# Moving the layernorm normalise step from GpSimd to the Vector engine, and adding unfused nops after some register-valued waits, in a raw Bass pre-LN two-layer GAT kernel

A Trainium2 kernel in raw Bass, reviewed for correctness before it was run.

## The reference

~~~python
import numpy as np
import jax
import jax.numpy as jnp
def _softmax(x, axis=-1):
    return jax.nn.softmax(x, axis=axis)
def _gelu(x):
    return jax.nn.gelu(x, approximate=True)
def _silu(x):
    return jax.nn.silu(x)
def _sigmoid(x):
    return jax.nn.sigmoid(x)
def _layernorm(x, axis=-1, eps=1e-05):
    m = jnp.mean(x, axis=axis, keepdims=True)
    v = jnp.var(x, axis=axis, keepdims=True)
    return (x - m) / jnp.sqrt(v + eps)
def _scatter_add(tgt, idx, src, axis=0):
    return tgt.at[idx].add(src)
def _segment_sum(src, seg, n):
    return jax.ops.segment_sum(src, seg, n)
kernel_name = 'mk_adj_preln_d1_adj_r2_118941'
def setup_inputs(seed: int=0):
    np.random.seed(seed)
    _w = jnp.asarray
    def _rec_inputs():
        import jax
        import jax.numpy as jnp
        _gk = jax.random.key(seed)
        x = -1.394e-06 + 0.9999 * jax.random.normal(jax.random.fold_in(_gk, 1), (64, 128, 256), jnp.float32)
        _w = (1.0 + jnp.arange(128, dtype=jnp.float32)) ** (-0.5)
        _w = _w / _w.mean()
        _pij = jnp.clip(0.03125 * _w[:, None] * _w[None, :], 0.0, 1.0)
        _a = jax.random.uniform(jax.random.fold_in(_gk, 2), (64, 128, 128)) < _pij
        adj = _a.astype(jnp.int32)
        return (x, adj)
    x, adj = _rec_inputs()
    def _L0_gnn_setup():
        import jax, jax.numpy as jnp
        import numpy as np
        NEG_INF = -1000000000.0
        NEG_SLOPE = 0.2
        def gat_layer(x, mask, W, a_src, a_dst, bias, concat):
            B, N, _ = x.shape
            H, F = a_src.shape
            xl = (x @ W).reshape(B, N, H, F)
            asrc = jnp.einsum('bnhf,hf->bnh', xl, a_src)
            adst = jnp.einsum('bnhf,hf->bnh', xl, a_dst)
            e = jax.nn.leaky_relu(asrc[:, :, None, :] + adst[:, None, :, :], NEG_SLOPE)
            e = jnp.where(mask[..., None], e, NEG_INF)
            attn = jax.nn.softmax(e, axis=1)
            out = jnp.einsum('bsdh,bshf->bdhf', attn, xl)
            if concat:
                out = out.reshape(B, N, H * F)
            else:
                out = out.mean(axis=2)
            return out + bias
        key = jax.random.key(seed)
        ks = jax.random.split(key, 10)
        B, N, Din, Fh, H, Dout = (8, 512, 256, 128, 4, 256)
        s = 0.05
        return {'adj': jax.random.randint(ks[0], (B, N, N), 0, 2, dtype=jnp.int32), 'x': jax.random.normal(ks[1], (B, N, Din), dtype=jnp.float32), 'W1': jax.random.normal(ks[2], (Din, H * Fh), dtype=jnp.float32) * s, 'att_src1': jax.random.normal(ks[3], (H, Fh), dtype=jnp.float32) * s, 'att_dst1': jax.random.normal(ks[4], (H, Fh), dtype=jnp.float32) * s, 'b1': jax.random.normal(ks[5], (H * Fh,), dtype=jnp.float32) * s, 'W2': jax.random.normal(ks[6], (H * Fh, Dout), dtype=jnp.float32) * s, 'att_src2': jax.random.normal(ks[7], (1, Dout), dtype=jnp.float32) * s, 'att_dst2': jax.random.normal(ks[8], (1, Dout), dtype=jnp.float32) * s, 'b2': jax.random.normal(ks[9], (Dout,), dtype=jnp.float32) * s}
    _L0_gnn_all = _L0_gnn_setup()
    _L0_gnn_in = {k: v for k, v in _L0_gnn_all.items() if k in ('W1', 'att_src1', 'att_dst1', 'b1', 'W2', 'att_src2', 'att_dst2', 'b2')}
    del _L0_gnn_all
    return {'x': x, 'adj': adj, 'L0_gnn_W1': _L0_gnn_in['W1'], 'L0_gnn_att_src1': _L0_gnn_in['att_src1'], 'L0_gnn_att_dst1': _L0_gnn_in['att_dst1'], 'L0_gnn_b1': _L0_gnn_in['b1'], 'L0_gnn_W2': _L0_gnn_in['W2'], 'L0_gnn_att_src2': _L0_gnn_in['att_src2'], 'L0_gnn_att_dst2': _L0_gnn_in['att_dst2'], 'L0_gnn_b2': _L0_gnn_in['b2']}
def reference(x, adj, L0_gnn_W1, L0_gnn_att_src1, L0_gnn_att_dst1, L0_gnn_b1, L0_gnn_W2, L0_gnn_att_src2, L0_gnn_att_dst2, L0_gnn_b2):
    import jax
    import jax.numpy as jnp
    def _L0_gnn_ref(adj, x, W1, att_src1, att_dst1, b1, W2, att_src2, att_dst2, b2):
        import jax, jax.numpy as jnp
        import numpy as np
        NEG_INF = -1000000000.0
        NEG_SLOPE = 0.2
        def gat_layer(x, mask, W, a_src, a_dst, bias, concat):
            B, N, _ = x.shape
            H, F = a_src.shape
            xl = (x @ W).reshape(B, N, H, F)
            asrc = jnp.einsum('bnhf,hf->bnh', xl, a_src)
            adst = jnp.einsum('bnhf,hf->bnh', xl, a_dst)
            e = jax.nn.leaky_relu(asrc[:, :, None, :] + adst[:, None, :, :], NEG_SLOPE)
            e = jnp.where(mask[..., None], e, NEG_INF)
            attn = jax.nn.softmax(e, axis=1)
            out = jnp.einsum('bsdh,bshf->bdhf', attn, xl)
            if concat:
                out = out.reshape(B, N, H * F)
            else:
                out = out.mean(axis=2)
            return out + bias
        B, N, _ = adj.shape
        mask = (adj > 0) | jnp.eye(N, dtype=bool)[None]
        h = jax.nn.elu(gat_layer(x, mask, W1, att_src1, att_dst1, b1, concat=True))
        h = gat_layer(h, mask, W2, att_src2, att_dst2, b2, concat=False)
        return h
    h = jnp.maximum(_layernorm(x, axis=-1), 0.0)
    x = x + _L0_gnn_ref(adj, h, L0_gnn_W1, L0_gnn_att_src1, L0_gnn_att_dst1, L0_gnn_b1, L0_gnn_W2, L0_gnn_att_src2, L0_gnn_att_dst2, L0_gnn_b2)
    return x
_drawn_inputs = setup_inputs
def setup_inputs(seed=0):
    import zlib
    import numpy as np
    out = dict(_drawn_inputs(seed))
    spreads = {}
    factors = {'L0_gnn_att_src1': 3.286,
     'L0_gnn_att_dst1': 8.0,
     'L0_gnn_att_src2': 4.494,
     'L0_gnn_att_dst2': 8.0}
    for name, (base, spread) in spreads.items():
        noise = np.random.default_rng([zlib.crc32(name.encode()), seed]).standard_normal(out[name].shape)
        drawn = base * np.exp(spread * noise) if base else spread * noise
        out[name] = jnp.asarray(drawn.astype(out[name].dtype))
    for name, factor in factors.items():
        out[name] = (out[name] * factor).astype(out[name].dtype)
    return out
~~~

## The kernel before

This version passed the check below.

~~~python
import concourse.bass as bass
from concourse import mybir
from contextlib import ExitStack
def preln_gat_residual_kernel(nc: bass.Bass, x, adj, W1, att_src1, att_dst1, b1, W2, att_src2, att_dst2, b2, out):
    fp32, bf16, i32 = mybir.dt.float32, mybir.dt.bfloat16, mybir.dt.int32
    ALU = mybir.AluOpType
    ACT = mybir.ActivationFunctionType
    AX = mybir.AxisListType
    NB, N, D = x.shape
    H, F = att_src1.shape
    DO = W2.shape[1]
    G = 4
    NG = NB // G
    KC = D // 128
    HALF = H // 2
    XW = HALF * F + H
    YW = DO + 2
    U = G * N
    NR = 24
    NEG = -float(2 ** 60)
    SLOPE = 0.2
    EPS = 1e-5
    assert H == G and N == 128 and F == 128 and D == 256 and DO == D
    ctx = ExitStack()
    with ctx:
        def sb(name, shape, dt=fp32):
            return ctx.enter_context(nc.sbuf_tensor(name, shape, dt))
        def pb(name, shape, dt=fp32):
            return ctx.enter_context(nc.psum_tensor(name, shape, dt))
        def sem(name):
            return ctx.enter_context(nc.semaphore(name))
        ident = sb("ident", [128, 128])
        ident_bf = sb("ident_bf", [128, 128], bf16)
        off_diag_neg = sb("off_diag_neg", [128, 128])
        pick_src = sb("pick_src", [NR, 4, 128], bf16)
        pick_dst = sb("pick_dst", [NR, 4, 128], bf16)
        pick_bias = sb("pick_bias", [68, H, N], bf16)
        w1 = sb("w1", [128, KC, 2, XW])
        w2 = sb("w2", [128, H, YW])
        a1_all = sb("a1_all", [128, 2, H, F])
        a2_all = sb("a2_all", [128, 2, DO])
        w_prod = sb("w_prod", [128, 2, 4, 256])
        b1_raw = sb("b1_raw", [68, F])
        b1_res = sb("b1_res", [68, 2, F])
        b1_part = sb("b1_part", [68, 3, F], bf16)
        b1_rows = sb("b1_rows", [68, F], bf16)
        b2_all = sb("b2_all", [128, DO])
        minus_half = sb("minus_half", [128, G])
        xs = sb("xs", [128, NB * D])
        adj_raw = sb("adj_raw", [128, 2, G, N], i32)
        neg_mask = sb("neg_mask", [128, 2, G, N], bf16)
        stats = sb("stats", [128, G, 6])
        mean_var = sb("mean_var", [128, 2, G, 2])
        var_eps = sb("var_eps", [128, G])
        rstd = sb("rstd", [128, 2, G])
        neg_mean = sb("neg_mean", [128, 2, G])
        hn = sb("hn", [128, 2, D])
        hT = sb("hT", [128, 2, KC, N])
        xl = sb("xl", [128, 4, 2, XW])
        cols_res = sb("cols_res", [128, 2, 2, 4])
        cols_part = sb("cols_part", [128, 2, 3, 2, 4], bf16)
        rows = sb("rows", [NR, 2, N], bf16)
        scaled = sb("scaled", [128, 2, U])
        z = sb("z", [128, 2, U])
        top = sb("top", [128, 2, 4])
        y = sb("y", [128, 2, U])
        e = sb("e", [128, 2, U])
        den = sb("den", [128, 2, 4])
        rden = sb("rden", [128, 2, 4])
        prob = sb("prob", [128, 2, U])
        probT = sb("probT", [128, 2, U])
        elu_exp = sb("elu_exp", [128, 2, U])
        elu_low = sb("elu_low", [128, 2, U])
        h1T = sb("h1T", [128, 2, U])
        xl2 = sb("xl2", [128, 2, G, YW])
        cols2_res = sb("cols2_res", [128, 2, 2, 4])
        cols2_part = sb("cols2_part", [128, 3, 2, 4], bf16)
        rows2 = sb("rows2", [NR, N], bf16)
        scaled2 = sb("scaled2", [128, U])
        z2 = sb("z2", [128, U])
        top2 = sb("top2", [128, 4])
        y2 = sb("y2", [128, U])
        e2 = sb("e2", [128, U])
        den2 = sb("den2", [128, 4])
        rden2 = sb("rden2", [128, 4])
        prob2 = sb("prob2", [128, U])
        prob2T = sb("prob2T", [128, U])
        result = sb("result", [128, 2, 2, DO])
        p_hT = pb("p_hT", [128, 512])
        p_xl = pb("p_xl", [128, 2, 512])
        p_score = pb("p_score", [128, 512])
        p_turn = pb("p_turn", [128, 512])
        p_o1 = pb("p_o1", [128, 512])
        p_xl2 = pb("p_xl2", [128, 512])
        p_o2 = pb("p_o2", [128, 512])
        p_rows = p_hT[:, 256:320].bitcast(bf16)
        p_rows2 = p_o2[:, 0:64].bitcast(bf16)
        S = {name: sem(name) for name in (
            "x_in0", "x_in1", "adj_in0", "adj_in1", "w1_in", "w2_in", "b1_in", "b2_in", "stored0", "stored1",
            "const_ready", "ident_ready", "pick_ready", "w1_prod", "w1_att", "w2_prod", "w2_att", "b1_step", "b1_ready",
            "stats_done", "mv_ready", "veps_done", "ln_ready", "hn_ready", "xb_ready", "mask_ready",
            "hT_done", "hT_ready", "xl_done", "xl_ready", "cols_step", "cols_ready", "rows_done", "rows_ready",
            "score_done", "scaled_ready", "z_ready", "top_ready", "y_ready", "e_ready", "den_done", "rden_ready",
            "prob_ready", "turn_done", "probT_ready", "o1_done", "eexp_ready", "elow_done", "h1T_ready",
            "xl2_done", "xl2_ready", "cols2_step", "cols2_ready", "rows2_done", "rows2_ready",
            "score2_done", "scaled2_ready", "z2_ready", "top2_ready", "y2_ready", "e2_ready", "den2_done",
            "rden2_ready", "prob2_ready", "turn2_done", "prob2T_ready", "o2_done", "result_ready")}
        def wait(eng, name, count):
            if not (isinstance(count, int) and count <= 0):
                eng.wait_ge(S[name], count)
        def graph(b):
            return not isinstance(b, int) or 0 <= b < NB
        def group(g):
            return not isinstance(g, int) or 0 <= g < NG
        def capped(v, top_value):
            return min(v, top_value) if isinstance(v, int) else v
        def per_slot(ap):
            return ap.unsqueeze(2).to_broadcast([128, 4, 128])
        def slots(ap):
            return ap.rearrange("p (a n) -> p a n", a=4)
        def run(eng, body):
            for i in (-1, 0, 1):
                body(i, i % 2, (i + 2) // 2 - 1)
            with eng.Fori(1, NG // 2 - 1) as r:
                body(2 * r, 0, r)
                body(2 * r + 1, 1, r)
            for i in range(NG - 2, NG + 2):
                body(i, i % 2, i // 2)
        block = ctx.enter_context(nc.Block())
        @block.sync
        def _(sp):
            def load_x(g, par):
                sp.dma_start(xs[:, bass.ds(g * G * D, G * D)].rearrange("p (b d) -> p b d", b=G),
                             x[bass.ds(g * G, G)].rearrange("b p d -> p b d")).then_inc(S[f"x_in{par}"], 16)
            def load_adj(g, par):
                sp.dma_start(adj_raw[:, par], adj[bass.ds(g * G, G)].rearrange("b s d -> s b d"))\
                  .then_inc(S[f"adj_in{par}"], 16)
            def body(i, par, r):
                if isinstance(i, int) and i == -1:
                    load_x(0, 0)
                    for c in range(KC):
                        for half in range(2):
                            sp.dma_start(w1[:, c, half, 0:HALF * F],
                                         W1[c * 128:(c + 1) * 128, half * HALF * F:(half + 1) * HALF * F])\
                              .then_inc(S["w1_in"], 16)
                    load_adj(0, 0)
                    load_x(1, 1)
                    load_adj(1, 1)
                    wait(sp, "b1_step", 1)
                    for p in range(3):
                        sp.dma_start(b1_raw[32 * p:32 * p + H, :], b1.rearrange("(h f) -> h f", h=H))\
                          .then_inc(S["b1_in"], 16)
                    sp.dma_start(w2[:, :, 0:DO], W2.rearrange("(h f) o -> f h o", h=H)).then_inc(S["w2_in"], 16)
                else:
                    if group(i + 2):
                        wait(sp, "stats_done", G * (i + 1))
                        load_x(i + 2, par)
                        wait(sp, "mask_ready", i + 1)
                        load_adj(i + 2, par)
                    j = i - 2
                    if group(j):
                        for pair in range(2):
                            wait(sp, "result_ready", 2 * j + pair + 1)
                            sp.dma_start(out[bass.ds(j * G + 2 * pair, 2)].rearrange("b p d -> p b d"),
                                         result[:, pair]).then_inc(S[f"stored{pair}"], 16)
            run(sp, body)
            wait(sp, "stored0", 16 * NG)
            wait(sp, "stored1", 16 * NG)
        @block.gpsimd
        def _(pool):
            count = {}
            def step(ins, name):
                count[name] = count.get(name, 0) + 1
                ins.then_inc(S[name], 1)
                pool.wait_ge(S[name], count[name])
            def setup():
                pool.memset(ident[:, :], 0.0).then_inc(S["const_ready"], 1)
                pool.memset(minus_half[:, :], -0.5).then_inc(S["const_ready"], 1)
                pool.memset(pick_src[:], 0.0).then_inc(S["const_ready"], 1)
                pool.memset(pick_dst[:], 0.0).then_inc(S["const_ready"], 1)
                pool.memset(pick_bias[:], 0.0).then_inc(S["const_ready"], 1)
                pool.memset(b1_rows[:], 0.0).then_inc(S["const_ready"], 1)
                pool.wait_ge(S["const_ready"], 6)
                pool.affine_select(out=ident[:, :], in_=ident[:, :], compare_op=ALU.not_equal, fill=1.0,
                                   base=0, pattern=[[-1, 128]], channel_multiplier=1).then_inc(S["ident_ready"], 1)
                pool.wait_ge(S["ident_ready"], 1)
                pool.tensor_copy(ident_bf[:, :], ident[:, :]).then_inc(S["ident_ready"], 1)
                pool.tensor_scalar(off_diag_neg[:, :], ident[:, :], -NEG, NEG, ALU.mult, ALU.add)\
                    .then_inc(S["ident_ready"], 1)
                n = 0
                for p in range(3):
                    for tile, first, per in ((pick_src, 0, 8), (pick_dst, 4, 8), (pick_bias, 0, 32)):
                        if n >= 3:
                            pool.wait_ge(S["pick_ready"], n - 2)
                        pool.affine_select(out=tile[:], in_=tile[:], compare_op=ALU.not_equal, fill=1.0,
                                           base=-(per * p + first), pattern=[[-1, 4], [0, 128]],
                                           channel_multiplier=1).then_inc(S["pick_ready"], 1)
                        n += 1
            def w1_products():
                pool.wait_ge(S["w1_in"], 16 * (2 * KC + 2))
                n = 0
                for c in range(KC):
                    for side in range(2):
                        if n >= 2:
                            pool.wait_ge(S["w1_att"], n - 1)
                        pool.tensor_tensor(w_prod[:, n % 2, 0:2, :], w1[:, c, :, 0:HALF * F],
                                           a1_all[:, side].rearrange("p (a b) f -> p a (b f)", a=2),
                                           ALU.mult).then_inc(S["w1_prod"], 1)
                        n += 1
            def w2_products():
                pool.wait_ge(S["w2_in"], 16 * 3)
                pool.wait_ge(S["w1_att"], 2 * KC)
                for side in range(2):
                    pool.tensor_tensor(w_prod[:, side], w2[:, :, 0:DO],
                                       a2_all[:, side].unsqueeze(1).to_broadcast([128, 4, DO]),
                                       ALU.mult).then_inc(S["w2_prod"], 1)
            def layernorm_terms(g, par):
                wait(pool, "mv_ready", G * (g + 1))
                wait(pool, "hn_ready", G * (g - 1))
                pool.tensor_scalar(var_eps[:, :], mean_var[:, par, :, 1], EPS, 0.0, ALU.add, ALU.add)\
                    .then_inc(S["veps_done"], 1)
                wait(pool, "veps_done", g + 1)
                pool.tensor_tensor(rstd[:, par], var_eps[:, :], minus_half[:, :], ALU.pow)\
                    .then_inc(S["ln_ready"], 1)
                pool.tensor_scalar(neg_mean[:, par], mean_var[:, par, :, 0], -1.0, 0.0, ALU.mult, ALU.add)\
                    .then_inc(S["ln_ready"], 1)
            def normalise_input(b, g, par, c):
                wait(pool, "ln_ready", 2 * (g + 1))
                wait(pool, "hT_done", b - 1)
                xb = xs[:, bass.ds(b * D, D)]
                pool.tensor_scalar(hn[:, c % 2], xb, neg_mean[:, par, c:c + 1], rstd[:, par, c:c + 1],
                                   ALU.add, ALU.mult).then_inc(S["hn_ready"], 1)
                if isinstance(b, int) and b == 0:
                    pool.wait_ge(S["b2_in"], 16)
                wait(pool, "hn_ready", b + 1)
                pool.tensor_tensor(xb, xb, b2_all[:, :], ALU.add).then_inc(S["xb_ready"], 1)
            def split(src, res, part, done, first, last_name):
                pool.tensor_copy(part[:, 0], src).then_inc(S[first], 1)
                wait(pool, first, done + 1)
                pool.tensor_tensor(res[:, 0], src, part[:, 0], ALU.subtract).then_inc(S[first], 1)
                wait(pool, first, done + 2)
                pool.tensor_copy(part[:, 1], res[:, 0]).then_inc(S[first], 1)
                wait(pool, first, done + 3)
                pool.tensor_tensor(part[:, 2], res[:, 0], part[:, 1], ALU.subtract).then_inc(S[last_name], 1)
            def subtract_top(dst, src, tops, name):
                pool.tensor_tensor(slots(dst), slots(src), per_slot(tops), ALU.subtract).then_inc(S[name], 1)
            def scale(dst, src, r, name):
                pool.tensor_tensor(slots(dst), slots(src), per_slot(r), ALU.mult).then_inc(S[name], 1)
            def body(i, par, r):
                if isinstance(i, int) and i == -1:
                    setup()
                    w1_products()
                for k in range(4):
                    t = 4 * i + k
                    j = i - 1
                    if k == 3 and group(j):
                        wait(pool, "xl2_ready", G * (j + 1))
                        wait(pool, "rows2_done", j)
                        split(xl2[:, 1 - par, :, DO:YW].rearrange("p b j -> p j b"), cols2_res[:], cols2_part[:],
                              3 * j, "cols2_step", "cols2_ready")
                    if graph(t - 1):
                        b = t - 1
                        wait(pool, "xl_ready", b + 1)
                        wait(pool, "rows_done", b - 1)
                        split(xl[:, (k - 1) % 4, :, HALF * F:XW], cols_res[:, 0:1].rearrange("p o a c -> p o a c"),
                              cols_part[:, (k - 1) % 2], 3 * b, "cols_step", "cols_ready")
                    if graph(t - 2):
                        b, q = t - 2, k % 2
                        wait(pool, "rden_ready", b + 1)
                        wait(pool, "turn_done", b - 1)
                        scale(prob[:, q], e[:, q], rden[:, q], "prob_ready")
                    if k == 0 and group(i - 2):
                        wait(pool, "rden2_ready", i - 1)
                        wait(pool, "turn2_done", i - 2)
                        scale(prob2[:, :], e2[:, :], rden2[:, :], "prob2_ready")
                    if k == 3 and group(i + 1):
                        layernorm_terms(i + 1, 1 - par)
                    if graph(t + 1):
                        c = (k + 1) % 4
                        g = i + (k + 1) // 4
                        normalise_input(t + 1, g, (par + (k + 1) // 4) % 2, c)
                    if graph(t - 1):
                        b, q = t - 1, (k - 1) % 2
                        wait(pool, "top_ready", b + 1)
                        wait(pool, "e_ready", b - 1)
                        subtract_top(y[:, q], z[:, q], top[:, q], "y_ready")
                    if k == 3 and group(j):
                        wait(pool, "top2_ready", j + 1)
                        wait(pool, "e2_ready", j)
                        subtract_top(y2[:, :], z2[:, :], top2[:, :], "y2_ready")
                if isinstance(i, int) and i == -1:
                    w2_products()
            run(pool, body)
        @block.scalar
        def _(act):
            for side, a in enumerate((att_src1, att_dst1)):
                act.dma_start(a1_all[:, side], a.partition_broadcast(128)).then_inc(S["w1_in"], 16)
            act.dma_start(b2_all[:, :], b2.partition_broadcast(128)).then_inc(S["b2_in"], 16)
            for side, a in enumerate((att_src2, att_dst2)):
                act.dma_start(a2_all[:, side], a.rearrange("a o -> (a o)").partition_broadcast(128))\
                   .then_inc(S["w2_in"], 16)
            def body(i, par, r):
                for k in range(4):
                    t = 4 * i + k
                    if graph(t):
                        wait(act, "hT_done", t + 1)
                        wait(act, "xl_done", t - 1)
                        act.activation(hT[:, k % 2], p_hT[:, 0:D].rearrange("p (c n) -> p c n", c=KC), ACT.Relu)\
                           .then_inc(S["hT_ready"], 1)
                    if k == 0 and group(i - 2):
                        wait(act, "y2_ready", i - 1)
                        wait(act, "prob2_ready", i - 2)
                        act.activation(e2[:, :], y2[:, :], ACT.Exp).then_inc(S["e2_ready"], 1)
                    if graph(t - 3):
                        b = t - 3
                        g = i + (k - 3) // 4
                        wait(act, "xl2_done", b + 1)
                        wait(act, "o2_done", 2 * (g - 1))
                        act.activation(xl2[:, (par + (k - 3) // 4) % 2, (k - 3) % 4, :], p_xl2[:, 0:YW], ACT.Copy)\
                           .then_inc(S["xl2_ready"], 1)
                    if graph(t - 1):
                        b, q = t - 1, (k - 1) % 2
                        wait(act, "rows_done", b + 1)
                        wait(act, "score_done", b - 1)
                        act.activation(rows[:, q], p_rows[0:NR, :], ACT.Copy).then_inc(S["rows_ready"], 1)
                    if k == 3 and group(i - 1):
                        wait(act, "rows2_done", i)
                        wait(act, "score2_done", i - 1)
                        act.activation(rows2[:, :], p_rows2[0:NR, :], ACT.Copy).then_inc(S["rows2_ready"], 1)
                    if graph(t - 2):
                        b, q = t - 2, k % 2
                        wait(act, "turn_done", b + 1)
                        wait(act, "o1_done", b - 1)
                        act.activation(probT[:, q], p_turn[:, :], ACT.Copy).then_inc(S["probT_ready"], 1)
                    if graph(t - 1):
                        b, q = t - 1, (k - 1) % 2
                        wait(act, "score_done", b + 1)
                        wait(act, "z_ready", b - 1)
                        act.activation(scaled[:, q], p_score[:, :], ACT.Copy, scale=SLOPE)\
                           .then_inc(S["scaled_ready"], 1)
                    if graph(t - 2):
                        b, q = t - 2, k % 2
                        wait(act, "o1_done", b + 1)
                        wait(act, "elow_done", b - 1)
                        act.activation(elu_exp[:, q], p_o1[:, :], ACT.Exp).then_inc(S["eexp_ready"], 1)
                    if graph(t):
                        wait(act, "xl_done", t + 1)
                        wait(act, "o1_done", t - 3)
                        act.activation(xl[:, k % 4], p_xl[:, :, 0:XW], ACT.Copy).then_inc(S["xl_ready"], 1)
                    if graph(t - 1):
                        b, q = t - 1, (k - 1) % 2
                        wait(act, "y_ready", b + 1)
                        wait(act, "prob_ready", b - 1)
                        act.activation(e[:, q], y[:, q], ACT.Exp).then_inc(S["e_ready"], 1)
                    if k == 3 and group(i - 1):
                        wait(act, "score2_done", i)
                        wait(act, "z2_ready", i - 1)
                        act.activation(scaled2[:, :], p_score[:, :], ACT.Copy, scale=SLOPE)\
                           .then_inc(S["scaled2_ready"], 1)
                    if k == 0 and group(i - 2):
                        wait(act, "turn2_done", i - 1)
                        wait(act, "o2_done", 2 * (i - 2))
                        act.activation(prob2T[:, :], p_turn[:, :], ACT.Copy).then_inc(S["prob2T_ready"], 1)
            run(act, body)
        @block.tensor
        def _(pe):
            def scores(bank_rows, mask_part, first_is_mask):
                if first_is_mask:
                    nc.tensor.matmul(p_score[:, :], mask_part, ident_bf[:, :].unsqueeze(1).to_broadcast([128, 4, 128]),
                                     start=True, stop=False)
                nc.tensor.matmul(p_score[:, :], bank_rows, pick_dst[:], start=not first_is_mask, stop=False)
                for a in range(4):
                    if not first_is_mask:
                        nc.tensor.matmul(p_score[:, a * 128:(a + 1) * 128], mask_part[:, a, :], ident_bf[:, :],
                                         start=False, stop=False)
                    mm = nc.tensor.matmul(p_score[:, a * 128:(a + 1) * 128], pick_src[:, a, :], bank_rows,
                                          start=False, stop=(a == 3))
                return mm
            def turn(src):
                for a in range(4):
                    mm = nc.tensor.transpose(p_turn[:, a * 128:(a + 1) * 128], src[:, a * 128:(a + 1) * 128], ident[:, :])
                return mm
            def body(i, par, r):
                if isinstance(i, int) and i == -1:
                    pe.wait_ge(S["ident_ready"], 3)
                    return
                for k in range(4):
                    t = 4 * i + k
                    if graph(t):
                        wait(pe, "hn_ready", t + 1)
                        wait(pe, "rows_ready", t - 1)
                        for c in range(KC):
                            mm = nc.tensor.transpose(p_hT[:, c * 128:(c + 1) * 128],
                                                     hn[:, k % 2, c * 128:(c + 1) * 128], ident[:, :])
                        mm.then_inc(S["hT_done"], 1)
                    if k in (1, 2) and group(i - 2):
                        j, pair = i - 2, k - 1
                        wait(pe, "prob2T_ready", j + 1)
                        wait(pe, "result_ready", 2 * j + pair)
                        for a in (2 * pair, 2 * pair + 1):
                            mm = nc.tensor.matmul(p_o2[:, (a % 2) * DO:(a % 2 + 1) * DO],
                                                  prob2T[:, a * 128:(a + 1) * 128], xl2[:, par, a, 0:DO],
                                                  start=True, stop=True)
                        mm.then_inc(S["o2_done"], 1)
                    if graph(t - 3):
                        b, q = t - 3, (k - 3) % 2
                        if isinstance(b, int) and b == 0:
                            pe.wait_ge(S["w2_att"], 2)
                        wait(pe, "h1T_ready", b + 1)
                        wait(pe, "xl2_ready", b)
                        for h in range(H):
                            mm = nc.tensor.matmul(p_xl2[:, 0:YW], h1T[:, q, h * 128:(h + 1) * 128], w2[:, h, :],
                                                  start=(h == 0), stop=(h == H - 1))
                        mm.then_inc(S["xl2_done"], 1)
                    if graph(t - 1):
                        b, q = t - 1, (k - 1) % 2
                        wait(pe, "cols_ready", b + 1)
                        wait(pe, "hT_ready", capped(t + 1, NB))
                        nc.tensor.transpose(p_rows[0:NR, :], cols_part[:, q].rearrange("p a b c -> p (a b c)"),
                                            ident_bf[:, :]).then_inc(S["rows_done"], 1)
                    if graph(t - 2):
                        b, q = t - 2, k % 2
                        wait(pe, "prob_ready", b + 1)
                        wait(pe, "probT_ready", b)
                        if k == 1 and group(i - 2):
                            wait(pe, "prob2T_ready", i - 1)
                        turn(prob[:, q]).then_inc(S["turn_done"], 1)
                    if k == 3 and group(i - 1):
                        wait(pe, "cols2_ready", i)
                        wait(pe, "result_ready", 2 * (i - 1))
                        nc.tensor.transpose(p_rows2[0:NR, :], cols2_part[:].rearrange("p a b c -> p (a b c)"),
                                            ident_bf[:, :]).then_inc(S["rows2_done"], 1)
                    if graph(t - 1):
                        b, q = t - 1, (k - 1) % 2
                        g = i + (k - 1) // 4
                        if isinstance(b, int) and b == 0:
                            pe.wait_ge(S["pick_ready"], 9)
                        wait(pe, "rows_ready", b + 1)
                        wait(pe, "mask_ready", g + 1)
                        wait(pe, "z_ready", b)
                        if k == 0 and group(i - 2):
                            wait(pe, "z2_ready", i - 1)
                        scores(rows[:, q], neg_mask[:, (par + (k - 1) // 4) % 2, (k - 1) % 4, :], True)\
                            .then_inc(S["score_done"], 1)
                    if graph(t - 2):
                        b, q = t - 2, k % 2
                        if isinstance(b, int) and b == 0:
                            pe.wait_ge(S["b1_ready"], 3)
                        wait(pe, "h1T_ready", b)
                        nc.tensor.matmul(p_o1[:, :], b1_rows[:, :], pick_bias[:], start=True, stop=False)
                        wait(pe, "probT_ready", b + 1)
                        wait(pe, "xl_ready", b + 1)
                        for h in range(H):
                            mm = nc.tensor.matmul(p_o1[:, h * 128:(h + 1) * 128],
                                                  xl[:, (k - 2) % 4, h // HALF, (h % HALF) * F:(h % HALF + 1) * F],
                                                  probT[:, q, h * 128:(h + 1) * 128], start=False, stop=(h == H - 1))
                        mm.then_inc(S["o1_done"], 1)
                    if graph(t):
                        if isinstance(t, int) and t == 0:
                            pe.wait_ge(S["w1_att"], 2 * KC)
                        wait(pe, "hT_ready", t + 1)
                        wait(pe, "xl_ready", t)
                        for half in range(2):
                            for c in range(KC):
                                mm = nc.tensor.matmul(p_xl[:, half, 0:XW], hT[:, k % 2, c, :], w1[:, c, half, :],
                                                      start=(c == 0), stop=(c == KC - 1))
                        mm.then_inc(S["xl_done"], 1)
                    if k == 3 and group(i - 1):
                        j = i - 1
                        wait(pe, "rows2_ready", j + 1)
                        wait(pe, "z_ready", capped(t, NB))
                        scores(rows2[:, :], neg_mask[:, 1 - par], False).then_inc(S["score2_done"], 1)
                    if k == 0 and group(i - 2):
                        wait(pe, "prob2_ready", i - 1)
                        wait(pe, "probT_ready", capped(t - 1, NB))
                        turn(prob2[:, :]).then_inc(S["turn2_done"], 1)
            run(pe, body)
        @block.vector
        def _(dve):
            def b1_parts():
                dve.wait_ge(S["b1_in"], 48)
                dve.tensor_copy(b1_part[:, 0], b1_raw[:, :]).then_inc(S["b1_step"], 1)
                dve.wait_ge(S["b1_step"], 2)
                dve.tensor_tensor(b1_res[:, 0], b1_raw[:, :], b1_part[:, 0], ALU.subtract).then_inc(S["b1_step"], 1)
                dve.wait_ge(S["b1_step"], 3)
                dve.tensor_copy(b1_part[:, 1], b1_res[:, 0]).then_inc(S["b1_step"], 1)
                dve.wait_ge(S["b1_step"], 4)
                dve.tensor_tensor(b1_part[:, 2], b1_res[:, 0], b1_part[:, 1], ALU.subtract).then_inc(S["b1_step"], 1)
                dve.wait_ge(S["b1_step"], 5)
                dve.wait_ge(S["const_ready"], 6)
                for p in range(3):
                    dve.tensor_copy(b1_rows[32 * p:32 * p + H, :], b1_part[32 * p:32 * p + H, p])\
                       .then_inc(S["b1_ready"], 1)
            def w1_columns():
                n = 0
                for c in range(KC):
                    for side in range(2):
                        dve.wait_ge(S["w1_prod"], n + 1)
                        dve.tensor_reduce(w1[:, c, side, HALF * F:XW],
                                          w_prod[:, n % 2, 0:2, :].rearrange("p a (b f) -> p (a b) f", f=F),
                                          AX.X, ALU.add).then_inc(S["w1_att"], 1)
                        n += 1
            def w2_columns():
                for side in range(2):
                    dve.wait_ge(S["w2_prod"], side + 1)
                    dve.tensor_reduce(w2[:, :, DO + side], w_prod[:, side], AX.X, ALU.add).then_inc(S["w2_att"], 1)
            def input_stats(b, par, c):
                dve.bn_stats(stats[:, c, :], xs[:, bass.ds(b * D, D)]).then_inc(S["stats_done"], 1)
                wait(dve, "stats_done", b + 1)
                dve.bn_aggr(mean_var[:, par, c, :], stats[:, c, :]).then_inc(S["mv_ready"], 1)
            def leaky_and_top(scaled_t, z_t, top_t, z_name, top_name, z_count):
                dve.tensor_tensor(z_t, p_score[:, :], scaled_t, ALU.max).then_inc(S[z_name], 1)
                wait(dve, z_name, z_count)
                dve.tensor_reduce(top_t, slots(z_t), AX.X, ALU.max).then_inc(S[top_name], 1)
            def denominators(e_t, den_t, rden_t, den_name, rden_name, count):
                dve.tensor_reduce(den_t, slots(e_t), AX.X, ALU.add).then_inc(S[den_name], 1)
                wait(dve, den_name, count)
                dve.reciprocal(rden_t, den_t).then_inc(S[rden_name], 1)
            def body(i, par, r):
                if isinstance(i, int) and i == -1:
                    dve.memset(b1_raw[:, :], 0.0).then_inc(S["b1_step"], 1)
                for k in range(4):
                    t = 4 * i + k
                    if graph(t - 2):
                        b, q = t - 2, k % 2
                        wait(dve, "e_ready", b + 1)
                        wait(dve, "prob_ready", b - 1)
                        denominators(e[:, q], den[:, q], rden[:, q], "den_done", "rden_ready", b + 1)
                    for c in ((0, 1), (2,), (3,), ())[k]:
                        if group(i + 1):
                            g = i + 1
                            if c == 0:
                                wait(dve, f"x_in{1 - par}", 16 * (r + 1 + par))
                                wait(dve, "ln_ready", 2 * (g - 1))
                            wait(dve, "mv_ready", G * (g - 1) + c + 1)
                            input_stats(G * g + c, 1 - par, c)
                    if k in (1, 2) and group(i - 2):
                        j, pair = i - 2, k - 1
                        wait(dve, "o2_done", 2 * j + pair + 1)
                        wait(dve, f"stored{pair}", 16 * j)
                        wait(dve, "xb_ready", G * j + 2 * pair + 2)
                        dve.tensor_tensor(result[:, pair].rearrange("p b d -> p (b d)"), p_o2[:, :],
                                          xs[:, bass.ds((G * j + 2 * pair) * D, 2 * D)], ALU.add)\
                           .then_inc(S["result_ready"], 1)
                    if k == 0 and group(i - 2):
                        wait(dve, "e2_ready", i - 1)
                        wait(dve, "prob2_ready", i - 2)
                        denominators(e2[:, :], den2[:, :], rden2[:, :], "den2_done", "rden2_ready", i - 1)
                    if isinstance(i, int) and i == -1 and k == 3:
                        w1_columns()
                    if k == 0 and group(i):
                        if isinstance(i, int) and i == 0:
                            dve.wait_ge(S["ident_ready"], 3)
                        wait(dve, f"adj_in{par}", 16 * (r + 1))
                        wait(dve, "score2_done", i - 1)
                        dve.scalar_tensor_tensor(out=neg_mask[:, par], in0=adj_raw[:, par], scalar=0.0,
                                                 in1=off_diag_neg[:, :].unsqueeze(1).to_broadcast([128, G, N]),
                                                 op0=ALU.is_le, op1=ALU.mult).then_inc(S["mask_ready"], 1)
                    if isinstance(i, int) and i == 0 and k == 0:
                        b1_parts()
                        w2_columns()
                    if graph(t - 1):
                        b, q = t - 1, (k - 1) % 2
                        wait(dve, "scaled_ready", b + 1)
                        wait(dve, "y_ready", b - 1)
                        leaky_and_top(scaled[:, q], z[:, q], top[:, q], "z_ready", "top_ready", b + 1)
                    if graph(t - 2):
                        b, q = t - 2, k % 2
                        wait(dve, "eexp_ready", b + 1)
                        wait(dve, "h1T_ready", b - 1)
                        dve.tensor_scalar(elu_low[:, q], elu_exp[:, q], 1.0, -1.0, ALU.min, ALU.add)\
                           .then_inc(S["elow_done"], 1)
                        wait(dve, "elow_done", b + 1)
                        wait(dve, "xl2_done", b - 1)
                        dve.tensor_tensor(h1T[:, q], p_o1[:, :], elu_low[:, q], ALU.max).then_inc(S["h1T_ready"], 1)
                    if k == 3 and group(i - 1):
                        j = i - 1
                        wait(dve, "scaled2_ready", j + 1)
                        wait(dve, "y2_ready", j)
                        leaky_and_top(scaled2[:, :], z2[:, :], top2[:, :], "z2_ready", "top2_ready", j + 1)
            run(dve, body)
_INS = ['x', 'adj', 'L0_gnn_W1', 'L0_gnn_att_src1', 'L0_gnn_att_dst1', 'L0_gnn_b1', 'L0_gnn_W2', 'L0_gnn_att_src2',
        'L0_gnn_att_dst2', 'L0_gnn_b2']
_OUTS = [((64, 128, 256), 'float32')]
def kernel(**inputs):
    import numpy as _np
    import concourse.bacc as _bacc
    from concourse import mybir as _mybir
    from concourse.bass_utils import run_bass_kernel_spmd as _run
    nc = _bacc.Bacc("TRN2", target_bir_lowering=False, num_devices=1)
    arrays, args = {}, []
    for name in _INS:
        a = _np.ascontiguousarray(inputs[name])
        arrays[f"in_{name}_dram"] = a
        args.append(nc.dram_tensor(f"in_{name}_dram", a.shape, _mybir.dt.from_np(a.dtype), kind="ExternalInput").ap())
    for i, (shape, dtype) in enumerate(_OUTS):
        dt = _mybir.dt.from_np(_np.dtype(dtype))
        args.append(nc.dram_tensor(f"out_{i}_dram", shape, dt, kind="ExternalOutput").ap())
    preln_gat_residual_kernel(nc, *args)
    r = _run(nc, [arrays], core_ids=[0])
    got = tuple(r.results[0][f"out_{i}_dram"] for i in range(len(_OUTS)))
    return got[0]
~~~

## The change

The change takes load off GpSimd by issuing the per-graph `(x - mean) * rstd` into `hn` from the Vector engine, while GpSimd keeps the in-place `x + b2` residual, now called `residual_side`. The handshake stays on the existing semaphores: `ln_ready` lets the Vector engine start, `hn_ready` releases TensorE and the residual add, and `hT_done` guards reuse of the two `hn` slots. A helper `held` also places a `nop(nofuse=True)` between a register-valued wait and the short instruction behind it inside the hardware loop.

~~~diff
--- before.py
+++ after.py
@@ -107,8 +107,11 @@
             "rden2_ready", "prob2_ready", "turn2_done", "prob2T_ready", "o2_done", "result_ready")}
         def wait(eng, name, count):
             if not (isinstance(count, int) and count <= 0):
                 eng.wait_ge(S[name], count)
+        def held(eng, count):
+            if not isinstance(count, int):
+                eng.nop(nofuse=True)
         def graph(b):
             return not isinstance(b, int) or 0 <= b < NB
         def group(g):
             return not isinstance(g, int) or 0 <= g < NG
@@ -216,30 +219,29 @@
                                        ALU.mult).then_inc(S["w2_prod"], 1)
             def layernorm_terms(g, par):
                 wait(pool, "mv_ready", G * (g + 1))
                 wait(pool, "hn_ready", G * (g - 1))
+                held(pool, g)
                 pool.tensor_scalar(var_eps[:, :], mean_var[:, par, :, 1], EPS, 0.0, ALU.add, ALU.add)\
                     .then_inc(S["veps_done"], 1)
                 wait(pool, "veps_done", g + 1)
                 pool.tensor_tensor(rstd[:, par], var_eps[:, :], minus_half[:, :], ALU.pow)\
                     .then_inc(S["ln_ready"], 1)
                 pool.tensor_scalar(neg_mean[:, par], mean_var[:, par, :, 0], -1.0, 0.0, ALU.mult, ALU.add)\
                     .then_inc(S["ln_ready"], 1)
-            def normalise_input(b, g, par, c):
-                wait(pool, "ln_ready", 2 * (g + 1))
-                wait(pool, "hT_done", b - 1)
+            def residual_side(b):
                 xb = xs[:, bass.ds(b * D, D)]
-                pool.tensor_scalar(hn[:, c % 2], xb, neg_mean[:, par, c:c + 1], rstd[:, par, c:c + 1],
-                                   ALU.add, ALU.mult).then_inc(S["hn_ready"], 1)
                 if isinstance(b, int) and b == 0:
                     pool.wait_ge(S["b2_in"], 16)
                 wait(pool, "hn_ready", b + 1)
                 pool.tensor_tensor(xb, xb, b2_all[:, :], ALU.add).then_inc(S["xb_ready"], 1)
             def split(src, res, part, done, first, last_name):
+                held(pool, done)
                 pool.tensor_copy(part[:, 0], src).then_inc(S[first], 1)
                 wait(pool, first, done + 1)
                 pool.tensor_tensor(res[:, 0], src, part[:, 0], ALU.subtract).then_inc(S[first], 1)
                 wait(pool, first, done + 2)
+                held(pool, done)
                 pool.tensor_copy(part[:, 1], res[:, 0]).then_inc(S[first], 1)
                 wait(pool, first, done + 3)
                 pool.tensor_tensor(part[:, 2], res[:, 0], part[:, 1], ALU.subtract).then_inc(S[last_name], 1)
             def subtract_top(dst, src, tops, name):
@@ -275,11 +277,9 @@
                         scale(prob2[:, :], e2[:, :], rden2[:, :], "prob2_ready")
                     if k == 3 and group(i + 1):
                         layernorm_terms(i + 1, 1 - par)
                     if graph(t + 1):
-                        c = (k + 1) % 4
-                        g = i + (k + 1) // 4
-                        normalise_input(t + 1, g, (par + (k + 1) // 4) % 2, c)
+                        residual_side(t + 1)
                     if graph(t - 1):
                         b, q = t - 1, (k - 1) % 2
                         wait(pool, "top_ready", b + 1)
                         wait(pool, "e_ready", b - 1)
@@ -506,9 +506,15 @@
                     dve.tensor_reduce(w2[:, :, DO + side], w_prod[:, side], AX.X, ALU.add).then_inc(S["w2_att"], 1)
             def input_stats(b, par, c):
                 dve.bn_stats(stats[:, c, :], xs[:, bass.ds(b * D, D)]).then_inc(S["stats_done"], 1)
                 wait(dve, "stats_done", b + 1)
+                held(dve, b)
                 dve.bn_aggr(mean_var[:, par, c, :], stats[:, c, :]).then_inc(S["mv_ready"], 1)
+            def normalise_input(b, g, par, c):
+                wait(dve, "ln_ready", 2 * (g + 1))
+                wait(dve, "hT_done", b - 1)
+                dve.tensor_scalar(hn[:, c % 2], xs[:, bass.ds(b * D, D)], neg_mean[:, par, c:c + 1],
+                                  rstd[:, par, c:c + 1], ALU.add, ALU.mult).then_inc(S["hn_ready"], 1)
             def leaky_and_top(scaled_t, z_t, top_t, z_name, top_name, z_count):
                 dve.tensor_tensor(z_t, p_score[:, :], scaled_t, ALU.max).then_inc(S[z_name], 1)
                 wait(dve, z_name, z_count)
                 dve.tensor_reduce(top_t, slots(z_t), AX.X, ALU.max).then_inc(S[top_name], 1)
@@ -533,8 +539,10 @@
                                 wait(dve, f"x_in{1 - par}", 16 * (r + 1 + par))
                                 wait(dve, "ln_ready", 2 * (g - 1))
                             wait(dve, "mv_ready", G * (g - 1) + c + 1)
                             input_stats(G * g + c, 1 - par, c)
+                    if graph(t + 1):
+                        normalise_input(t + 1, i + (k + 1) // 4, (par + (k + 1) // 4) % 2, (k + 1) % 4)
                     if k in (1, 2) and group(i - 2):
                         j, pair = i - 2, k - 1
                         wait(dve, "o2_done", 2 * j + pair + 1)
                         wait(dve, f"stored{pair}", 16 * j)
~~~

## The check

The check is the build for the chip, then a run in the instruction-level simulator with its race detector on. The run must end, and the outputs must be finite and agree with the reference within bounds. The ways it can end:

A. it passes
B. a data race: two accesses to the same memory (SBUF, PSUM or DRAM) that nothing orders, a PSUM bank conflict among them
C. a semaphore race: a wait that different increments can meet, or an increment or clear that is not ordered with a wait and can change what the wait sees
D. deadlock or hang: instructions wait on each other for ever, whether the build finds the cycle, the simulator stops, or the run times out
E. NaN or inf turns up in an output or on the way
F. wrong values: finite, but they differ from the reference by more than the check allows
G. a read of memory that was never written or still holds another tile's data, or an access out of bounds
H. the build refuses the kernel: no space, an operand or instruction that the hardware rules do not allow, or a check of the builder such as low-precision accumulation
I. the chip stops the program with an error

## The review, before the run

The move turns an order internal to GpSimd into a two-way handshake between GpSimd and the Vector engine. Program order on both queues therefore matters most, above all in the prologue trip `i = -1`, where setup work is interleaved.

**Prologue, least trusted place.** Trace `body(-1, 1, -1)` on both engines.

GpSimd runs `setup()` and then `w1_products()` before its `k` loop.
- `w1_products` makes four products through the two slots of `w_prod`.
- For `n >= 2` it executes `pool.wait_ge(S["w1_att"], n - 1)`, so the third product needs `w1_att >= 1`.
- The only incrementer of `w1_att` is `w1_columns()` on the Vector engine.
- `layernorm_terms(0, 0)`, the first producer of `ln_ready`, comes later, at `k == 3`.

The Vector engine runs the `b1_raw` memset and then the statistics of graphs 0 to 3 at `k = 0, 1, 2`. These need only `x_in0 >= 16` and its own semaphores.
- At `k = 3`, `t = -1`, so `graph(t + 1)` is `graph(0)`, which is true.
- The new call is `normalise_input(0, 0, 0, 0)`. Its first line is `wait(dve, "ln_ready", 2 * (g + 1))`, that is `ln_ready >= 2`.
- `w1_columns()`, guarded by `i == -1 and k == 3`, stands after this call in the same trip.

This closes a cycle. The Vector engine waits for `ln_ready` 2, which GpSimd gives only after `w1_products`. GpSimd waits for `w1_att` 1, which the Vector engine gives only after the normalise. At that point `w1_prod` is 2, `w1_att` is 0, `ln_ready` is 0 and `mv_ready` is 4.

Neither wait is skipped: both counts are positive integers, and each queue runs in order. Before the change the `ln_ready` wait sat on GpSimd behind `layernorm_terms`, so the Vector engine reached `w1_columns` freely.

The others stall behind it. TensorE wants `hn_ready >= 1`, ScalarE wants `hT_done >= 1`, and SP stops at `mask_ready >= 1` after loading x group 2.

**Steady state, apart from the prologue.**
- `hn` slots: `wait(dve, "hT_done", b - 1)` covers the reader of graph `b - 2`. Safe.
- `xs` in place: `residual_side` waits `hn_ready >= b + 1`, so the normalise has read the bytes. The statistics precede it on the Vector queue and `mv_ready` / `ln_ready` cover them. Safe.
- `rstd` and `neg_mean`: GpSimd rewrites a parity after `hn_ready >= G * (g - 1)`, which now is a proper cross-engine guard. Safe.
- `var_eps` reuse: the previous residual waited on an `hn_ready` that itself followed `ln_ready >= 2 * g`, so the earlier `pow` has finished. Safe.
- `mean_var` reuse: `wait(dve, "ln_ready", 2 * (g - 1))` is unchanged. Safe.
- Later `k == 3` trips: `layernorm_terms(i + 1)` needs statistics issued by `k = 2` and an `rden_ready` issued before the normalise on the Vector queue. No cycle there.
- Counts: 64 `hn_ready` and 64 `xb_ready` increments, one incrementing engine each. Safe.

**Operands and numerics.** `tensor_scalar` takes two fp32 `[128, 1]` pointer scalars, which meets the shared-dtype rule on the Trainium skill's VectorE page. All inputs start at partition 0. The arithmetic is the same as before, add then multiply in fp32.

**The nops.** `held` acts only for non-integer counts, so it emits only inside `Fori`. The wait stays ahead of the nop and the consumer stays behind both in the same queue. The one doubt is whether the builder accepts `nofuse`; that keyword looks intended for the layer that fuses nops.

**Remedy.** Put `w1_columns()` before the normalise call in the `i == -1, k == 3` trip. GpSimd can then finish `w1_products` and reach `layernorm_terms(0)`.

Chances: A 3%, B 2%, C 1%, D 90%, E 0.5%, F 0.5%, G 0.5%, H 2%, I 0.5%.

Forecast: D

## The result

The version deadlocked.

~~~text
DeadlockException: Deadlock detected!
simulate(): machine quiescent with 26 timeline(s) still parked — deadlock:
  core 0 I-1001: parked on DeviceAcquire { device: Engine { engine: Activation, component: WAIT_STAGE }, role: OTHER, parts: DeviceParts { mask: 65535, mode: 0 } }
  core 0 I-1003: parked on DeviceAcquire { device: Engine { engine: Activation, component: WAIT_STAGE }, role: OTHER, parts: DeviceParts { mask: 65535, mode: 0 } }
  core 0 I-1005: parked on DeviceAcquire { device: Engine { engine: Activation, component: WAIT_STAGE }, role: OTHER, parts: DeviceParts { mask: 65535, mode: 0 } }
  core 0 I-1007: parked on DeviceAcquire { device: Engine { engine: Activation, component: WAIT_STAGE }, role: OTHER, parts: DeviceParts { mask: 65535, mode: 0 } }
  core 0 I-1009: parked on DeviceAcquire { device: Engine { engine: Activation, component: WAIT_STAGE }, role: OTHER, parts: DeviceParts { mask: 65535, mode: 0 } }
  core 0 I-1011: parked on DeviceAcquire { device: Engine { engine: Activation, component: WAIT_STAGE }, role: OTHER, parts: DeviceParts { mask: 65535, mode: 0 } }
  core 0 I-1678: parked on DeviceAcquire { device: Engine { engine: PE, component: WAIT_STAGE }, role: OTHER, parts: DeviceParts { mask: 65535, mode: 0 } }
  core 0 I-1678: parked on SemWait { wait: SyncWait { sync_type: semaphore, id: 123, ant_name: Some("hn_ready"), wait_mode: sem_ge_imm, wait_value: Some(1), wait_reg: None }, receive_overhead_ns: 29 }
  core 0 I-1679: parked on DeviceAcquire { device: Engine { engine: PE, component: WAIT_STAGE }, role: OTHER, parts: DeviceParts { mask: 65535, mode: 0 } }
  core 0 I-1681: parked on DeviceAcquire { device: Engine { engine: PE, component: WAIT_STAGE }, role: OTHER, parts: DeviceParts { mask: 65535, mode: 0 } }
  core 0 I-248: parked on SemWait { wait: SyncWait { sync_type: semaphore, id: 114, ant_name: Some("w1_att"), wait_mode: sem_ge_imm, wait_value: Some(1), wait_reg: None }, receive_overhead_ns: 35 }
  core 0 I-250: parked on DeviceAcquire { device: Engine { engine: Pool, component: WAIT_STAGE }, role: OTHER, parts: DeviceParts { mask: 65535, mode: 0 } }
  core 0 I-252: parked on DeviceAcquire { device: Engine { engine: Pool, component: WAIT_STAGE }, role: OTHER, parts: DeviceParts { mask: 65535, mode: 0 } }
  core 0 I-254: parked on DeviceAcquire { device: Engine { engine: Pool, component: WAIT_STAGE }, role: OTHER, parts: DeviceParts { mask: 65535, mode: 0 } }
  core 0 I-255: parked on DeviceAcquire { device: Engine { engine: Pool, component: WAIT_STAGE }, role: OTHER, parts: DeviceParts { mask: 65535, mode: 0 } }
[cut]
~~~

## The repair

A later version passed the same check. Against the failing version:

~~~diff
--- before.py
+++ after.py
@@ -251,7 +251,6 @@
             def body(i, par, r):
                 if isinstance(i, int) and i == -1:
                     setup()
-                    w1_products()
                 for k in range(4):
                     t = 4 * i + k
                     j = i - 1
@@ -289,6 +288,7 @@
                         wait(pool, "e2_ready", j)
                         subtract_top(y2[:, :], z2[:, :], top2[:, :], "y2_ready")
                 if isinstance(i, int) and i == -1:
+                    w1_products()
                     w2_products()
             run(pool, body)
         @block.scalar
~~~

## Which parts matter

Each of these was run through the same check:

- only the part of the repair at lines 254 to 254 (from `w1_products()`) of the failing version: deadlocked, as before
- only the part of the repair at lines 292 to 292 (from `w2_products()`) of the failing version: deadlocked, as before

## Why

The fault is an order between two engines in the prologue trip `body(-1, 1, -1)`, where both queues interleave setup work with the first graph's layernorm.

GpSimd, in code order:
1. It runs `setup()`.
2. It runs `w1_products()`. The products for `n = 0` and `n = 1` go out. Before the third it executes `pool.wait_ge(S["w1_att"], n - 1)`, which is `w1_att >= 1`.
3. Only afterwards, at `k == 3` of the loop, comes `layernorm_terms(0, 0)`, the first code that increments `ln_ready`.

The Vector engine, in code order:
1. It clears `b1_raw` and runs `input_stats` for graphs 0 to 3 at `k = 0, 1, 2`. That brings `mv_ready` to 4.
2. At `k = 3`, `t = -1`, so `graph(t + 1)` is true. The added call `normalise_input(0, 0, 0, 0)` starts with `wait(dve, "ln_ready", 2 * (g + 1))`, which is `ln_ready >= 2`.
3. Only afterwards in the same trip comes `w1_columns()`, the sole incrementer of `w1_att`.

So each wait stands ahead of the increment the other engine needs. GpSimd's step 2 waits for the Vector engine's step 3, which is behind its step 2. The Vector engine's step 2 waits for GpSimd's step 3, which is behind its step 2. With `w1_att` and `ln_ready` both at 0, nothing moves.

Before the change, the `ln_ready` wait was on GpSimd behind `layernorm_terms`, so the Vector engine reached `w1_columns()` without it.

The tool text agrees. I-248 is parked on `w1_att` with value 1, and the instructions listed after it are queued for Pool. I-1678 on PE is parked on `hn_ready` with value 1, the first `hn` that the blocked normalise would have announced. The Vector engine's own wait is not in the printed part of the list; that it is `ln_ready >= 2` follows from the code.

The repair moves `w1_products()` from before GpSimd's loop to after it. GpSimd now reaches `layernorm_terms(0, 0)` with `mv_ready` at 4 and raises `ln_ready` to 2. The Vector engine normalises graph 0, which also meets the `hn_ready` wait in `residual_side(0)`, and goes on to `w1_columns()`. GpSimd then leaves its loop and issues the products. Nothing in GpSimd's loop at `i = -1` reads `w_prod`, and TensorE still waits for `w1_att` before its first use of `w1`. This cures the cycle.

The two lines of the repair are one move, and neither works alone:
- Removing the early call alone deadlocked. By the code, no one then increments `w1_prod`, and `w1_columns()` waits for `w1_prod >= 1` for ever. That is a different blockage; its message is not shown.
- Adding the late call alone deadlocked. The early call is still there and blocks GpSimd at the same wait.

The `held` nops have no part in this. They emit nothing in the prologue, where all counts are integers, and the repair leaves them in the passing version. Whether they gain anything is not shown.

Moving `w1_columns()` ahead of the normalise on the Vector engine should break the cycle from the other end: not run.

## On a chip

The same hang is to be expected on a chip, because the cycle lies in the kernel's own semaphore waits on two queues that the Trainium skill's "TensorE: Matmul & The Clock Gate" page calls strict FIFO. The skill's "Debugging Trainium Hangs" page lists unsatisfiable semaphore waits as a cause of kernel hangs, and such an execute ends in a timeout. No chip run is shown.

## The review in hindsight

The review was right. The step that decided it was tracing the trip `i = -1` on both engines and noting that `w1_columns()` "stands after this call in the same trip", while `layernorm_terms(0, 0)` stands behind `w1_products` on GpSimd. Putting values to the semaphores (`w1_prod` 2, `w1_att` 0, `ln_ready` 0, `mv_ready` 4) showed that both waits were positive and neither could be met. The printed `w1_att` and `hn_ready` waits match what it predicted for GpSimd and TensorE.

Its doubt about the builder accepting `nofuse` came to nothing: the failing version reached the simulator with the nops in it, and they remain in the version that passed.

Its remedy reorders the Vector engine, whereas the repair that was run reorders GpSimd. Either breaks the cycle by the code, but only the latter has been run.

## What to carry to other kernels

When an instruction moves from one engine to another, its waits move with it, and everything behind it on the new queue now depends on them. List what the new queue increments after the moved wait, and check whether the engine that must satisfy that wait needs any of it first. Trace prologue trips separately: the deadlock here ran through one-time setup code, placed ahead of the loop on GpSimd and between the loop's steps on the Vector engine. When setup is moved to break such a cycle, removing the old call and adding the new one belong together, since each half alone still deadlocked here.
